# A change to a kernel

A Trainium2 kernel in raw Bass. Each change is traced through the code before it is run; then its result is given, and at the end why.

## The inputs

From the reference program:

~~~python
kernel_name = 'mk_hybrid_d1_jaxref_r8_02cb15'
~~~

The reference program's inputs, by name, type and shape:

~~~text
L0_attn_a_x: float32 [2, 1024, 256]
L0_attn_a_w_qkv: float32 [256, 288]
L0_attn_a_b_qkv: float32 [288]
L0_attn_a_w_fc: float32 [256, 256]
L0_attn_a_b_fc: float32 [256]
L0_attn_b_Wq: float32 [256, 256]
L0_attn_b_Wk: float32 [256, 256]
L0_attn_b_Wv: float32 [256, 256]
L0_attn_b_Wo: float32 [256, 256]
L0_ffn_w12: float32 [8, 256, 256]
L0_ffn_w3: float32 [8, 256, 128]
L0_ffn_router_w: float32 [8, 256]
L0_ffn_expert_bias: float32 [8]
L0_ffn_sw1: float32 [1024, 256]
L0_ffn_sw2: float32 [1024, 256]
L0_ffn_sw3: float32 [256, 1024]
~~~

## The kernel

This version passes the check below. Parts that the changes do not touch are left out, as marked.

~~~python
from contextlib import ExitStack
import numpy as np
import concourse.bass as bass
from concourse import mybir
F32 = mybir.dt.float32
F32R = mybir.dt.float32r
BF16 = mybir.dt.bfloat16
U16 = mybir.dt.uint16
U32 = mybir.dt.uint32
ACT = mybir.ActivationFunctionType
ALU = mybir.AluOpType
AX = mybir.AxisListType
NB, N, E = 2, 1024, 256
H, D = 16, 16
P = 128
T = NB * N
TT = T // P
CH = 512
NCH = T // CH
TC = CH // P
# ... lines 21 to 24 left out
HALF = QT // 2
# ... lines 26 to 30 left out
SPAIRS = (2 * T // P + NEXP) // 2
# ... lines 32 to 37 left out
ITEMS = [(u, 0) for u in range(3)] + [(u, 1) for u in range(3)] + [(u, c) for u in range(3, SHARED) for c in (0, 1)] + \
        [(u, c) for u in range(SHARED) for c in (2, 3)]
OPENING = 3
RANK_AT, FIND_AT = 6, 13
ROUTE_BEHIND = {3: (0,), 4: (1,), 5: (2,), 6: (4, 5), 7: (6,), 13: (7,), 14: (8,), 15: (9,)}
FIND_BEHIND = {8: (0, 1, 2), 9: (3,), 10: (4,), 11: (5,), 12: (6,), 13: (7,)}
FIND = 10
UNIT_IN_ROUTED = 4
EXPERT_BEHIND = {12: 6, 14: 7}
COMBINE_BEHIND = [{18: 3, 19: 3, 20: 3, 21: 1, 22: 3, 23: 3, 24: 1, 25: 1, 26: 1, 27: 3, 28: 3, 29: 3, 30: 3, 31: 1},
                  {**{e: 3 for e in range(18, 28)}, 28: 2}]
STATS_BEHIND = {21: 0, 24: 1}
NORMAL_BEHIND = {25: 0, 26: 1}
TURNED = {27: 0, 28: 1}
ROOTS_BEHIND = 18
WIDTH = 3 * E
# ... lines 54 to 59 stand in the diff
FAR = -32768.0
GROUPS = [(0, 3), (3, 2), (5, 1)]
LOAD_BEHIND = [1, 9, 17]
SBANKS = 3
KM_BANKS = (0, 1, 2)
SU_BANKS = (3, 6, 7)
def score_units():
    units = []
    for qt in range(QT):
        if qt >= HALF:
            units += [(qt, 0, j, 1, CH, False) for j in range(4)]
        width = P * (qt % HALF + 1)
        share = min(4, CH // width)
# ... lines 73 to 78 stand in the diff
BY_HALVES = sorted(BY_KEYS, key=lambda quad: (quad[1], quad[0]))
NQ = len(BY_KEYS)
PIECES = 4 * NQ
HALF_PIECES = 4 * HALF
def quads(s):
    return BY_HALVES if s == 0 else BY_KEYS
def last_of(s, part):
    return max(n for n, (_, a) in enumerate(quads(s)) if a == part)
def queries(s, q):
    kt, part = quads(s)[q]
    return max(CH * part, P * kt), CH * (part + 1)
def quarter(s, q):
    kt, part = quads(s)[q]
    if s == 0 and part:
        return kt % 2, 1 - kt // 2 % 2
    return kt % 2, part
def last_quad(S, q):
    own, former = ([n for n in range(NQ) if quarter(t % STEPS, n) == quarter(S % STEPS, q)] for t in (S, S - 1))
    at = own.index(q)
    if at:
        return NQ * S + own[at - 1]
# ... lines 100 to 105 stand in the diff
    cost = np.array([share * width + P for _, _, _, share, width, _ in SU] + [4 * CH], float)
    through = np.cumsum(cost) / cost.sum()
    behind = [[] for _ in at]
    left = range(BEFORE_PIECES[l], len(SU))
    for i, u in enumerate(left):
        behind[(SECOND_AT[l] - 1) * i // len(left)].append((0, u))
    behind[SECOND_AT[l]] += [(1, 0), (0, NSU - 1)]
    for i in range(AHEAD[l]):
        behind[SECOND_AT[l] + (HALF_PIECES - SECOND_AT[l]) * i // AHEAD[l]].append((1, 1 + i))
    n = HALF_PIECES
    for u in range(1 + AHEAD[l], NSU):
        t = at[SECOND_AT[l]] + (SECOND_BY - at[SECOND_AT[l]]) * (u - AHEAD[l]) / (NSU - 1 - AHEAD[l])
        while at[n] < t - 1e-9:
            n += 1
        behind[n].append((1, u))
    for s in range(2, STEPS):
        for u, t in enumerate(s - 1 - lead + through):
            while at[n] < t - 1e-9 or u > 1 and n < PIECES - 1:
# ... lines 124 to 138 left out
PBUFS = 6
# ... lines 140 to 145 left out
def qkv_index(l, c, m):
    return (l and NCH * len(QKV[0])) + QKV_ORDER[l].index((c, m))
PART_KINDS = [QKV[l][m][0] for l in range(2) for _ in range(NCH) for m in range(SPLIT[l])]
# ... lines 149 to 162 left out
def wait(eng, sem, count):
    if not isinstance(count, int) or count > 0:
        eng.wait_ge(sem, count)
# ... lines 166 to 171 left out
def program(nc, x, w_a, b_a, fc_a, b_fc, w_b, fc_b, w_units, router, ebias, iota, consts, slopes, krows, out):
# ... lines 173 to 178 left out
    inverses = nc.dram_tensor("inverses", (2 * STEPS, 2, 4, CH), F32).ap()
    k_parts = [nc.dram_tensor(f"k_parts{l}", (NB, 3, D, (1, H)[l], N), BF16).ap() for l in range(2)]
    rows = nc.dram_tensor("rows", (T, E), F32).ap()
    outs = nc.dram_tensor("outs", (SLOTS, E), F32).ap()
    rows_v = rows.rearrange("(t p) e -> p t e", p=P)
    outs_v = outs.rearrange("(i a p) e -> i p a e", a=2, p=P)
    with ExitStack() as ctx:
        def sb(name, shape, dt):
            return ctx.enter_context(nc.sbuf_tensor(name, shape, dt))
        def sem(name):
            return ctx.enter_context(nc.semaphore(name))
        xs = sb("xs", [P, TT, E], F32)
        st = sb("st", [P, TT, 6], F32)
        mv = sb("mv", [P, TT, 2], F32)
        ve = sb("ve", [P, TT], F32)
# ... lines 194 to 204 stand in the diff
        bias_fc = sb("bias_fc", [P, E], F32)
        rt_h, rt_l = (sb(f"rt_{n}", [P, KE, P], F32R) for n in "hl")
        ebb = sb("ebb", [P, NEXP], F32)
        steps_in = sb("steps_in", [P, NEXP + TT + 2 * SPAIRS + P + 1], F32)
        iota8, tile_starts, tile_nos = steps_in[:, 0:NEXP], steps_in[:, NEXP:NEXP + TT], steps_in[:, NEXP + TT:NEXP + TT + 2 * SPAIRS]
        columns, own_row = steps_in[:, NEXP + TT + 2 * SPAIRS:-1], steps_in[:, -1:]
        share = sb("share", [P, 2, TT], F32)
        posf = sb("posf", [P, 2, TT], F32)
        pos = sb("pos", [P, 2, TT], U32)
        pos_part = sb("pos_part", [P, 2, 2 * TT], U32)
        pos_partf = sb("pos_partf", [P, 2, 2 * TT], F32)
        source_f = sb("source_f", [P, 2 * SPAIRS], F32)
        source = sb("source", [P, 2 * SPAIRS], U32)
        tail = sb("tail", [P, 2 * SPAIRS, NEXP], F32)
        owner = sb("owner", [P, 2, 2 * SPAIRS], F32)
        offset = sb("offset", [P, 2 * SPAIRS], U32)
        mc = sb("mc", [P, 2, 4, QT], F32)
        mab = sb("mab", [P, 2, 2, 4, HALF], F32)
        nmx = sb("nmx", [32, 2, 3, P], BF16)
        nmr = sb("nmr", [32, P], F32)
        sums = sb("sums", [P, 2, 2, CH // 32], F32)
        kb = 1024
        size = [32 * kb, 32 * kb, 48 * kb, 32 * kb, 8 * kb, 4 * kb, 6 * kb]
        base = [((nc.sbuf_base + 63) // 64) * 64]
        for n in size:
            base.append(base[-1] + n)
        ctx.enter_context(nc.sbuf_tensor("arena", [P, base[-1] - nc.sbuf_base], mybir.dt.uint8))
        def region(r, plan):
            at, found = base[r], []
            for name, shape, dt in plan:
                found.append(nc.alloc_sbuf_tensor_at(name, shape, dt, offset=at))
                at += int(np.prod(shape[1:])) * (2 if dt == BF16 else 4)
            assert at <= base[r] + size[r], (name, at - base[r])
            return found
        (pt,) = region(0, [("pt", [P, 2, 4, N], F32)])
        xt_h, xt_l = region(0, [(f"xt_{n}", [P, KE, T], F32R) for n in "hl"])
        ot, inv = region(1, [("ot", [P, G // 2, T], F32), ("inv", [P, 2, N], F32)])
        yb, yr, hml = region(1, [("yb", [P, 2, CH], F32), ("yr", [P, 2, CH], F32), ("hml", [P, PBUFS, 3, CH], BF16)])
        (wexp_raw,) = region(1, [("wexp_raw", [P, NEXP * WIDTH], F32)])
        (wexp_l,) = region(1, [("wexp_l", [P, NEXP * WIDTH], F32R)])
        at = base[1] + 24 * kb
        sc, sel, eq0, eq1, top, idx = (
            nc.alloc_sbuf_tensor_at(n, [P, TT, NEXP], U32 if n == "idx" else F32, offset=at + 512 * m)
            for m, n in enumerate(("sc", "sel", "eq0", "eq1", "top", "idx")))
        rank, filled, cum, chosen, over = (nc.alloc_sbuf_tensor_at(n, [P, NEXP, TT], F32, offset=at + 3072 + 512 * m)
# ... lines 250 to 255 stand in the diff
        (wu_raw,) = region(2, [("wu_raw", [P, RING, 2, WIDTH], F32)])
        hf, sg = (nc.alloc_sbuf_tensor_at(n, [P, 2, CH], F32, offset=base[2] + (24 + 4 * m) * kb)
                  for m, n in enumerate(("hf", "sg")))
        hh, hl = (nc.alloc_sbuf_tensor_at(n, [P, 2, CH], F32R, offset=base[2] + (32 + 4 * m) * kb)
                  for m, n in enumerate(("hh", "hl")))
        rows_out = nc.alloc_sbuf_tensor_at("rows_out", [P, 3, 2, E], F32, offset=base[2] + 40 * kb)
        in_tile = nc.alloc_sbuf_tensor_at("in_tile", [P, 2 * TT, P], BF16, offset=base[2] + 40 * kb)
        xn2 = nc.alloc_sbuf_tensor_at("xn2", [P, 2, TC, E], F32, offset=base[2] + 40 * kb)
        back = nc.alloc_sbuf_tensor_at("back", [P, GBUFS, E], F32, offset=base[2] + 40 * kb)
        (vp,) = region(3, [("vp", [P, TT, H, 32], F32)])
        wexp_h, rx_h, rx_l = region(3, [("wexp_h", [P, NEXP * WIDTH], F32R), ("rx_h", [P, 2, KE, 2 * P], F32R),
                                        ("rx_l", [P, 2, KE, 2 * P], F32R)])
        at_tile = nc.alloc_sbuf_tensor_at("at_tile", [P, 2 * TT, 2, 2 * SPAIRS], BF16, offset=base[3] + 24 * kb)
        is_tile = nc.alloc_sbuf_tensor_at("is_tile", [P, 2 * TT, 2 * SPAIRS], BF16, offset=base[3] + 29 * kb)
        sg8 = nc.alloc_sbuf_tensor_at("sg8", [NEXP, NCH, CH], F32, offset=base[3] + 24 * kb)
# ... lines 271 to 276 left out
        st_ps = [ctx.enter_context(nc.psum_tensor(f"st_ps{n}", [P, N], F32)) for n in range(2)]
        o_ps = ctx.enter_context(nc.psum_tensor("o_ps", [P, N], F32))
        su_ps = [ctx.enter_context(nc.psum_tensor(f"su_ps{n}", [P, CH], F32)) for n in range(2)]
        bank = [st_ps[0][:, 0:CH], st_ps[0][:, CH:N], st_ps[1][:, 0:CH], st_ps[1][:, CH:N],
                o_ps[:, 0:CH], o_ps[:, CH:N], su_ps[0][:, :], su_ps[1][:, :]]
# ... lines 282 to 284 left out
        const_ready, w_split, ones_set = sem("const_ready"), sem("w_split"), sem("ones_set")
# ... lines 286 to 308 left out
        su_ready, su_used, mc_done, nm_step, nm_done = (sem(n) for n in ("su_ready", "su_used", "mc_done", "nm_step", "nm_done"))
# ... lines 310 to 324 left out
        def first_queries(rows, half):
            return qs[rows, 0, :, :].rearrange("p j n -> p (j n)")[:, 4 * CH * half:4 * CH * half + 4 * CH].rearrange("p (j n) -> p j n", j=4)
        def query_columns(s, rows, j, lo, hi):
            if s == 0:
                return first_queries(rows, lo // CH)[:, j, lo % CH:lo % CH + hi - lo]
            return qs[rows, s % SBANKS, j, lo:hi]
        def exponentials(s, q, lo, hi):
            own, at = quarter(s, q)
            first = CH * (at - quads(s)[q][1])
# ... lines 334 to 346 left out
        def qkv_bank(n):
            first = NCH * len(QKV[0])
            return bank[4 + n % 4] if n < first else bank[(n - first) % 3]
        rank_bank, found_bank = (bank[2 * ((e + 1) % 2)] for e in (RANK_AT, FIND_AT))
        def tr_bank(p, c, k):
            if p == 2:
                return bank[KE * c + k], None
            i = KE * c + k
            if p % 2:
                return bank[i if c < 2 else (6 + k if c == 2 else 2 + k)], None
            return bank[i % 4], i - 4 if i >= 4 else None
# ... lines 358 to 373 left out
        def _(sp):
            for c in range(NCH):
                sp.dma_start(xs[:, TC * c:TC * c + TC, :], x_v[:, TC * c:TC * c + TC, :]).then_inc(x_in[c], 16)
                if c == 0:
                    sp.dma_start(cst[:, :, :], consts).then_inc(const_in, 16)
# ... lines 379 to 388 left out
            def send_parts(l, c):
                for m in range(SPLIT[l]):
# ... lines 391 to 397 left out
                    sp.dma_start(dst[rows * mt:rows * mt + rows, :, CH * late:CH * late + CH],
# ... lines 399 to 418 left out
            def load_gates():
                at = slice(ROWS + ALIBI + 3, ROWS + ALIBI + 3 + GATES)
                r = G % SBANKS
                sp.dma_start(ks[at, r, :, :].bitcast(U16), krows[ALIBI + 3:ALIBI + 3 + GATES, :].unsqueeze(1).to_broadcast([GATES, 4, N])).then_inc(gates_in, 16)
                sp.dma_start(qs[at, r, :, :].bitcast(U16), krows[ALIBI + 3 + GATES:, :].unsqueeze(1).to_broadcast([GATES, 4, N])).then_inc(gates_in, 16)
            def load_half(l, half):
# ... lines 425 to 427 left out
                cols = slice(CH * half, CH * half + CH)
# ... lines 429 to 448 left out
            def gather_sums(S, part):
                sp.wait_ge(ou_done, 2 * S + part + 1)
                sp.dma_start(sums[:, 0, part, :], ou[D * (1 - S % 2):P:32, CH * part:CH * part + CH]).then_inc(sums_in, 16)
            def spread_inverses(S, part):
# ... lines 453 to 457 left out
                for j in range(4):
                    row = 32 * j + D * (S % 2)
                    sp.dma_start(inv[row:row + D, S % 2, CH * part:CH * part + CH],
# ... lines 461 to 557 left out
        def _(pool):
            pool.memset(mhalf[:, :], -0.5).then_inc(ones_set, 1)
            pool.memset(zero[:, :], 0.0).then_inc(ones_set, 1)
            def rstds(p, first=0, end=NCH):
                for c in range(first, end):
                    t = slice(TC * c, TC * c + TC)
                    pool.wait_ge(ln_aggr, TT * p + TC * (c + 1))
                    pool.tensor_scalar(ve[:, t], mv[:, t, 1], EPS, None, ALU.add).then_inc(ln_var, 1)
# ... lines 566 to 575 left out
            def mask_exponentials(l, s):
                S = step_no(l, s)
                for q in range(NQ):
                    kt, _ = quads(s)[q]
                    lo, _ = queries(s, q)
                    if lo == P * kt:
                        if masks_after(l, s):
                            block = exponentials(s, q, lo, lo + P)
                            pool.wait_ge(p_ready, PIECES * S + 4 * q + 4)
                            pool.affine_select(block, block, [[0, 4], [1, P]], ALU.is_ge, 0.0, base=0, channel_multiplier=-1).then_inc(masked, 1)
# ... lines 586 to 593 left out
                        elif s and kt in DIVIDE_BEHIND:
                            divide(l, s - 1, DIVIDE_BEHIND.index(kt))
# ... lines 596 to 607 left out
            def divide(l, s, part):
                b, g = divmod(s, G)
                n0 = N * b + CH * part
                half = slice(CH * part, CH * part + CH)
                pool.wait_ge(inv_in, 64 * (2 * step_no(l, s) + part + 1))
                own = ot[:, g // 2, n0:n0 + CH]
                if g % 2 == 0:
                    pool.tensor_tensor(own, ou[:, half], inv[:, 0, half], ALU.mult).then_inc(ot_done, 1)
                else:
# ... lines 617 to 619 left out
                    pool.tensor_tensor(own, own, ou[:, half], ALU.add).then_inc(ot_done, 1)
            def add_bias(first, end):
                pool.wait_ge(wfc_in, 32)
                for t in range(first, end):
                    pool.wait_ge(xn_done, t + 1)
                    pool.tensor_tensor(xs[:, t, :], xs[:, t, :], bias_fc[:, :], ALU.add).then_inc(bias_added, 1)
# ... lines 626 to 655 left out
            def gather(f):
                for b, count in enumerate(outs_count(SPAIRS * (f + 1))):
                    pool.wait_ge(outs_out[b], count)
                for n in range(2 * TT):
                    t, j = divmod(n, 2)
                    wait(pool, combined, 2 * TT * f + n - GBUFS + 1)
# ... lines 662 to 697 left out
        def _(pe):
            def transpose_chunk(p, c):
# ... lines 700 to 704 left out
                for k in range(KE):
# ... lines 706 to 708 left out
                    for t in range(TC):
                        last = pe.transpose(out_b[:, P * t:P * t + P], normal_rows(p, c)[:, t, P * k:P * k + P], ident)
                    last.then_inc(tr_done, 1)
            def qkv_group(l, c, m):
                kind, mt = QKV[l][m]
                tok = slice(CH * c, CH * c + CH)
# ... lines 715 to 722 left out
                if l == 0:
                    wait(pe, rest_done, n - 3)
# ... lines 725 to 738 left out
            def qkv_a():
                transpose_chunk(0, 0)
                for c in range(NCH):
# ... lines 742 to 752 left out
                    for t in range(TC):
                        last = pe.transpose(bank[4 + n % 4][:, 32 * t:32 * t + 32],
                                            yb[0:32, c % 2, P * t:P * t + P], ident[0:32, 0:32])
                    last.then_inc(vt_done, 1)
            def qkv_b():
                pe.wait_ge(w_split, 6)
                pe.wait_ge(h_done, FS)
                for c, m in QKV_ORDER[1]:
                    if c >= 2 and m == 0:
                        pe.wait_ge(xtl_done, KE * (2 * NCH + c + 1))
                    qkv_group(1, c, m)
                    if (c, m) in TURN_BEHIND:
                        transpose_chunk(2, TURN_BEHIND[c, m])
                    for u in range(*UNITS_BEHIND_GROUP.get((c, m), (0, 0))):
                        query_major(1, 0, u)
                    if (c, m) == FIRST_BEHIND:
                        transpose_half(1, 0)
# ... lines 770 to 776 stand in the diff
                    if l == 0 and s == G:
                        pe.wait_ge(keys_in[1], 16 * (len(GROUPS) + 1))
                if s == 0 and u in (0, FIRST_HALF):
                    pe.wait_ge(half_in[u // FIRST_HALF], 16 * (2 * len(GROUPS) * (l + 1) + l))
                if s == 0 and u == 0:
                    pe.wait_ge(keys_in[0], 16 * (l + 1))
                    if l:
                        pe.wait_ge(xtl_done, KE * (2 * NCH + NCH))
                if l == 0 and s == 0 and u in (1, 2):
                    pe.wait_ge(rest_done, split_index(0, NCH - 1, u) + 1)
                out_b = bank[SU_BANKS[n % len(SU_BANKS)]]
                wait(pe, su_used, n - len(SU_BANKS) + 1)
                rows = ROWS + l * ALIBI
                for a in range(share):
# ... lines 791 to 798 stand in the diff
                S = step_no(l, 0)
                if half:
                    pe.wait_ge(mc_done, S + 1)
                else:
                    pe.wait_ge(su_used, unit_base(S) + FIRST_HALF)
                if l == 0 and half == 0:
                    pe.wait_ge(vc_done, NCH)
                if l and half == 0:
                    pe.wait_ge(xtl_done, KE * (2 * NCH + NCH))
                pe.transpose(bank[4 + half][0:16, 0:P], mab[:, 1, half, :, :].rearrange("p j t -> p (j t)"), ident).then_inc(turned_half, 1)
            def transpose_maxima(l, s):
                S = step_no(l, s)
                n = unit_base(S) + NSU - 1
                pe.wait_ge(mc_done, S + 1)
                pe.wait_ge(su_used, n - len(SU_BANKS) + 1)
                pe.transpose(bank[SU_BANKS[n % len(SU_BANKS)]][0:32, 0:P], mc[:, S % 2, :, :].rearrange("p j t -> p (j t)"), ident).then_inc(su_ready, 1)
            def key_major(l, s, q, j):
# ... lines 816 to 822 left out
                wait(pe, p_ready, n - len(KM_BANKS) + 1)
# ... lines 824 to 826 left out
                diagonal = lo == P * kt and not masks_after(l, s)
                last = pe.matmul(bank[KM_BANKS[n % len(KM_BANKS)]][:, lo - CH * part:hi - CH * part], key_stack(l, s)(j)[0:rows, P * kt:P * kt + P],
                                 query_columns(s, slice(0, rows), j, lo, hi), start=True, stop=not diagonal)
                if diagonal:
                    last = pe.matmul(bank[KM_BANKS[n % len(KM_BANKS)]][:, lo - CH * part:lo - CH * part + P], identb, mask_k, start=False, stop=True)
                last.then_inc(st_ready, 1)
            def values(l, s, q):
# ... lines 834 to 836 left out
                if kt == 0:
                    wait(pe, ou_done, 2 * S - 1 + part)
# ... lines 839 to 847 left out
            def attention(l):
# ... lines 849 to 856 left out
                for n in range(PIECES * STEPS):
# ... lines 858 to 865 left out
                    for ahead, u in UNITS_BEHIND[l][n]:
                        if u < len(SU):
# ... lines 868 to 876 left out
            def output_projection(l, tt):
                n, t = divmod(TT * l + tt, 2)
                if tt == 0:
                    pe.wait_ge(wfc_in, 16 * (l + 2))
                    pe.wait_ge(su_used, unit_base(STEPS * (l + 1)))
# ... lines 882 to 885 left out
                for i in range(G // 2):
                    last = pe.matmul(bank[6 + n % 2][:, E * t:E * t + E], ot[:, i, P * tt:P * tt + P], wfc[:, i, :],
# ... lines 888 to 890 left out
            def route(f, c):
# ... lines 892 to 895 left out
                tok = slice(CH * c, CH * c + CH)
                split_product(pe, bank[4 + c], [(rt_h[:, k, :], rt_l[:, k, :], xt_h[:, k, tok], xt_l[:, k, tok])
                                                for k in range(KE)]).then_inc(rt_done, 1)
            def transpose_scores(f):
                pe.wait_ge(sig_done, NCH * (f + 1))
                for t in range(TT):
                    last = pe.transpose(bank[6][:, NEXP * t:NEXP * t + NEXP], sg8[:, t // TC, P * (t % TC):P * (t % TC) + P], ident[0:NEXP, 0:NEXP])
# ... lines 903 to 926 left out
            def up(f, e):
# ... lines 928 to 930 left out
                _, r = unit_turn(f, m)
                tok = slice(CH * c, CH * c + CH)
# ... lines 933 to 936 left out
                wait(pe, h_done, s - 1)
# ... lines 938 to 947 left out
                for a, ready in enumerate((g_ready, u_ready)):
                    split_product(pe, bank[2 * (e % 2) + a], [
                        (wu[:, r, 0, E * a + P * k:E * a + P * k + P], wu[:, r, 1, E * a + P * k:E * a + P * k + P],
                         xt_h[:, k, tok], xt_l[:, k, tok]) for k in range(KE)]).then_inc(ready, 1)
            def down(f, e):
                s = FS * f + e
                u, c = ITEMS[e]
                _, r = unit_turn(f, unit_of(e))
# ... lines 956 to 964 left out
                for t in range(TC):
                    ts = slice(P * t, P * t + P)
                    out_b = bank[4 + 2 * (c % 2) + t // 2][:, E * (t % 2):E * (t % 2) + E]
# ... lines 968 to 975 left out
            def count_ranks(f):
# ... lines 977 to 979 left out
                pe.matmul(rank_bank[:, 0:TT * NEXP], before_it, taken, start=True, stop=True)
                pe.matmul(rank_bank[:, TT * NEXP:2 * TT * NEXP], all_ones, taken, start=True, stop=True).then_inc(rank_done, 1)
# ... lines 982 to 988 left out
            def routed(f):
                at = {}
                def turn_rows(i):
# ... lines 992 to 997 left out
                    for a in range(2):
                        for k in range(KE):
                            last = pe.transpose(bank[n % 2][:, 2 * P * k + P * a:2 * P * k + P * a + P],
                                                rows_in[:, n % RPAIRS, a, P * k:P * k + P], ident)
                    last.then_inc(rtr_done, 1)
                def up_rows(i):
# ... lines 1004 to 1008 left out
                    _, (at[2 * i], at[2 * i + 1]) = nc.values_load_multi_w_load_instructions(
                        offset[0:1, 2 * i:2 * i + 2], [mybir.EngineType.PE], min_val=0, max_val=WIDTH * (NEXP - 1),
                        skip_runtime_bounds_check_because="VectorE takes the minimum with the last expert's place", bass_reorder=False)
                    pe.wait_ge(rxl_done, n + 1)
                    wait(pe, rh_done, n - 1)
                    for a in range(2):
                        ts = slice(P * a, P * a + P)
                        w = at[2 * i + a]
                        last = split_product(pe, bank[2 + n % 2][:, E * a:E * a + E], [
# ... lines 1018 to 1020 left out
                def turn_hidden(i):
# ... lines 1022 to 1027 left out
                    for a in range(2):
                        last = pe.transpose(bank[4 + n % 2][:, P * a:P * a + P], rh[:, n % 2, a, :], ident)
                    last.then_inc(rht_done, 1)
                def down_rows(i):
# ... lines 1032 to 1037 left out
                    for a in range(2):
                        ts = slice(P * a, P * a + P)
                        w = at.pop(2 * i + a)
                        last = split_product(pe, bank[6 + n % 2][:, E * a:E * a + E], [
# ... lines 1042 to 1070 left out
            pe.wait_ge(const_ready, 3)
# ... lines 1072 to 1081 left out
        def _(act):
            def x_hi(p, c):
                for k in range(KE):
                    n = KE * (NCH * p + c) + k
                    act.wait_ge(tr_done, n + 1)
                    act.copy(xt_h[:, k, CH * c:CH * c + CH], tr_bank(p, c, k)[0]).then_inc(xth_done, 1)
            def qkv(l):
# ... lines 1089 to 1091 left out
                for c, m in QKV_ORDER[l]:
# ... lines 1093 to 1095 left out
                    src = qkv_bank(n)
                    if kind == "v":
                        act.wait_ge(vp_set, 1)
                        tt = TC * c + 2 * mt
                        values = src.rearrange("p (t g o m) -> p t g o m", t=2, o=2, m=4 * D)
                        for t in range(2):
                            for odd in range(2):
                                dst = vp[:, tt + t, :, D * odd:D * odd + D].rearrange("p (g o j) d -> p g o j d", o=2, j=4)
                                last = act.copy(dst[:, :, odd, :, :],
                                                values[:, t, :, odd, :].rearrange("p g (j d) -> p g j d", d=D))
                        last.then_inc(values_taken, 1)
                    else:
                        y = split_index(l, c, m)
                        bias = {"bias": bias_a[:, m:m + 1]} if l == 0 else {}
                        wait(act, parts_out[y % PBUFS], 16 * (y // PBUFS))
                        act.activation(hml[:, y % PBUFS, part_slot(y, 0), :], src, ACT.Identity, **bias).then_inc(high_done, 1)
                        if kind == "kv":
                            wait(act, vt_done, c - 1)
                            act.activation(yb[0:32, c % 2, :], src[0:32, :], ACT.Identity, bias=bias_a[0:32, m:m + 1]).then_inc(kv_copied, 1)
# ... lines 1115 to 1123 left out
            def middle(y):
                act.wait_ge(rest_done, y + 1)
                act.copy(hml[:, y % PBUFS, 1, :], yr[:, y % 2, :]).then_inc(mid_done, 1)
# ... lines 1127 to 1140 left out
            def attention(l):
                def take_output(S, part):
                    act.wait_ge(pv_done, NQ * S + 1 + last_of(S % STEPS, part))
                    wait(act, ot_done, 2 * S + part - 1)
                    act.copy(ou[:, CH * part:CH * part + CH], o_ps[:, CH * part:CH * part + CH]).then_inc(ou_done, 1)
                for s in range(STEPS):
                    S = step_no(l, s)
                    for n in range(PIECES):
# ... lines 1149 to 1155 left out
                        act.activation(exponentials(s, q, lo, hi)[:, j, :], bank[KM_BANKS[i % len(KM_BANKS)]][:, lo - CH * part:hi - CH * part], ACT.Exp,
                                       scale=1 / np.sqrt(D)).then_inc(p_ready, 1)
                        if 1 <= s < STEPS - 2 and n in LOAD_BEHIND:
                            load_stack(l, s + 2, LOAD_BEHIND.index(n))
# ... lines 1160 to 1164 left out
            def route(f, first, end):
                for c in range(first, end):
                    act.wait_ge(rt_done, NCH * f + c + 1)
                    act.activation(sg8[:, c, :], bank[4 + c][0:NEXP, :], ACT.Sigmoid).then_inc(sig_done, 1)
            def gate(f, e):
                s = FS * f + e
                act.wait_ge(g_ready, s + 1)
                wait(act, h_done, s - 1)
                act.activation(sg[:, e % 2, :], bank[2 * (e % 2)], ACT.Silu).then_inc(silu_done, 1)
                if f == 0 and e in TURNED:
                    x_hi(2, TURNED[e])
            def high(f, e):
                s = FS * f + e
                act.wait_ge(h_done, s + 1)
                wait(act, down_done, s - 1)
                act.copy(hh[:, e % 2, :], hf[:, e % 2, :]).then_inc(hh_done, 1)
# ... lines 1181 to 1194 left out
            def routed(f):
                def rows_high(i):
                    n = SPAIRS * f + i
                    act.wait_ge(rtr_done, n + 1)
                    wait(act, rup_done, n - 1)
                    act.copy(rx_h[:, n % 2, :, :].rearrange("p k m -> p (k m)"), bank[n % 2]).then_inc(rxh_done, 1)
                def gate_rows(i):
                    n = SPAIRS * f + i
                    act.wait_ge(rup_done, n + 1)
                    wait(act, rh_done, n - 1)
                    act.activation(rsg[:, n % 2, :, :], bank[2 + n % 2].rearrange("p (a g m) -> p a g m", a=2, g=2)[:, :, 0, :],
                                   ACT.Silu).then_inc(rsilu_done, 1)
                def hidden_high(i):
                    n = SPAIRS * f + i
                    act.wait_ge(rht_done, n + 1)
                    wait(act, rdown_done, n - 1)
                    act.copy(rh_h[:, n % 2, :], bank[4 + n % 2][:, 0:2 * P]).then_inc(rhh_done, 1)
                def take_rows(i):
                    n = SPAIRS * f + i
                    act.wait_ge(rdown_done, n + 1)
                    wait(act, outs_out[n % 3], 16 * (n // 3))
                    act.copy(rows_out[:, n % 3, :, :].rearrange("p a e -> p (a e)"), bank[6 + n % 2]).then_inc(ry_done, 1)
# ... lines 1217 to 1233 left out
            def unit_high(f, n):
                turn, r = unit_turn(f, n)
                act.wait_ge(unit_in[r], 16 * (turn + 1))
                act.copy(wu[:, r, 0, :], wu_raw[:, r, 1, :]).then_inc(unit_high_done, 1)
            def expert_high(f, e):
                cols = slice(WIDTH * e, WIDTH * e + WIDTH)
                act.wait_ge(wexp_in[e], 16 * (f + 1))
                act.copy(wexp_h[:, cols], wexp_raw[:, cols]).then_inc(exp_high_done, 1)
            def unit_item(f, e):
                gate(f, e)
                high(f, e)
                if e in EXPERT_BEHIND:
                    expert_high(f, EXPERT_BEHIND[e])
                if e % 2 and RING <= (e + 3) // 2 < 2 * SHARED and e != 2 * SHARED - 1:
                    unit_high(f, (e + 3) // 2)
            def feed_forward(f):
                for e in range(OPENING, 2 * SHARED):
                    unit_item(f, e)
                routed(f)
                for e in range(2 * SHARED, FS):
                    unit_item(f, e)
            act.wait_ge(ones_set, 2)
# ... lines 1256 to 1262 stand in the diff
            act.copy(wp_h[:, :, 0:3 * P], wraw[:, :, 0:3 * P]).then_inc(w_split, 1)
            act.wait_ge(bias_in, 16)
            for l in range(2):
                qkv(l)
                attention(l)
                between(l)
                feed_forward(l)
        @block.vector
        def _(dve):
            def stats(p, c):
                if p == 0:
                    dve.wait_ge(x_in[c], 16)
                elif p % 2:
                    dve.wait_ge(fc_added, TT // 2 * (p // 2) + 2 * (c + 1))
                else:
# ... lines 1278 to 1284 left out
            def normalise(p, c):
                dve.wait_ge(ln_rstd, NCH * p + c + 1)
                if p % 2 == 0 or c < 2:
                    wait(dve, tr_done, KE * (NCH * p + c - 1))
# ... lines 1289 to 1292 left out
            def lows(p, c):
                for k in range(KE):
                    n = KE * (NCH * p + c) + k
                    dve.wait_ge(xth_done, n + 1)
                    dve.tensor_tensor(xt_l[:, k, CH * c:CH * c + CH], tr_bank(p, c, k)[0],
                                      xt_h[:, k, CH * c:CH * c + CH].bitcast(F32), ALU.subtract).then_inc(xtl_done, 1)
            def split(l, c, m):
                y = split_index(l, c, m)
                src, high = qkv_bank(qkv_index(l, c, m)), hml[:, y % PBUFS, part_slot(y, 0), :]
# ... lines 1302 to 1304 left out
                wait(dve, parts_done, y - 1)
                if l == 0:
                    dve.scalar_tensor_tensor(yr[:, y % 2, :], src, bias_a[:, m:m + 1], high, ALU.add, ALU.subtract).then_inc(rest_done, 1)
                else:
                    dve.tensor_tensor(yr[:, y % 2, :], src, high, ALU.subtract).then_inc(rest_done, 1)
            def take_values(c):
                n = qkv_index(0, c, 0)
                dve.wait_ge(vt_done, c + 1)
                src = bank[4 + n % 4][:, 0:32 * TC].rearrange("p (t m) -> p t m", m=32)[:, :, D:32]
                dve.tensor_copy(vp[:, TC * c:TC * c + TC, 0, 0:D], src)
                dve.tensor_copy(vp[:, TC * c:TC * c + TC, 4, D:32], src).then_inc(vc_done, 1)
# ... lines 1316 to 1364 left out
                split(1, 2, 2)
                maxima(1, 0, 4, 6)
                split(1, 2, 3)
                maxima(1, 0, 6, FIRST_HALF + 1)
                half_parts(1, 0)
                maxima(1, 0, FIRST_HALF + 1, 14)
                split(1, 3, 0)
                maxima(1, 0, 14, 17)
                split(1, 3, 1)
                maxima(1, 0, 17, 20)
                split(1, 3, 2)
                maxima(1, 0, 20, 23)
                split(1, 3, 3)
                maxima(1, 0, 23, NSU - 1)
            def maxima(l, s, first, end):
# ... lines 1380 to 1386 stand in the diff
                if s == 0 and qt < HALF:
                    to = mab[:, 1, 0, j0:j0 + share, qt]
                elif qt < HALF:
# ... lines 1390 to 1397 stand in the diff
                dve.scalar_tensor_tensor(nmr[rows, :], src, -1.0, nmx[rows, a, 0, :], ALU.mult, ALU.subtract).then_inc(taken, 1)
                dve.wait_ge(taken, count)
                dve.tensor_copy(nmx[rows, a, 1, :], nmr[rows, :]).then_inc(nm_step, 1)
                dve.wait_ge(nm_step, 2 * done)
                dve.tensor_tensor(nmx[rows, a, 2, :], nmr[rows, :], nmx[rows, a, 1, :], ALU.subtract).then_inc(nm_done, 1)
            def half_parts(l, half):
                S = step_no(l, 0)
                if half:
                    dve.wait_ge(su_used, unit_base(S) + NSU - 1)
                    dve.tensor_tensor(mab[:, 1, 1, :, :], mab[:, 0, 0, :, :], mab[:, 0, 1, :, :], ALU.max).then_inc(mc_done, 1)
                    maximum(l, 1, 0)
                dve.wait_ge(turned_half, 2 * l + half + 1)
                negative_parts(bank[4 + half][0:16, 0:P], slice(0, 16), half, half_taken, 2 * l + half + 1, maxima_count(l, 0, half))
            def maxima_parts(l, s):
                S = step_no(l, s)
                n = unit_base(S) + NSU - 1
                a = S % 2
                dve.wait_ge(su_used, n)
                dve.tensor_tensor(mc[:, a, :, HALF:QT], mab[:, a, 0, :, :], mab[:, a, 1, :, :], ALU.max).then_inc(mc_done, 1)
                dve.wait_ge(su_ready, n + 1)
                negative_parts(bank[SU_BANKS[n % len(SU_BANKS)]][0:32, 0:P], slice(0, 32), a, su_used, n + 1, maxima_count(l, s, 0))
# ... lines 1419 to 1421 left out
            def divide_last(l, part):
                n0 = N * (NB - 1) + CH * part
                half = slice(CH * part, CH * part + CH)
# ... lines 1425 to 1427 left out
                own = ot[:, G // 2 - 1, n0:n0 + CH]
                dve.tensor_tensor(ou[:, half], ou[:, half], inv[:, 1, half], ALU.mult).then_inc(odd_done, 1)
                dve.wait_ge(odd_done, 2 * l + part + 1)
                dve.tensor_tensor(own, own, ou[:, half], ALU.add).then_inc(ot_done, 1)
# ... lines 1432 to 1447 left out
            def add_projection(l, q):
# ... lines 1449 to 1453 left out
                dve.tensor_tensor(pair, bank[6 + n % 2], pair, ALU.add).then_inc(fc_added, 1)
            def between(l):
# ... lines 1456 to 1484 left out
                dve.tensor_copy(sc[:, :, :].rearrange("p t e -> p (t e)"), bank[6][:, 0:TT * NEXP]).then_inc(rt_used, 1)
            def route(f, stage):
# ... lines 1487 to 1494 left out
                if stage == 0:
                    dve.wait_ge(router_in, 32)
                    dve.wait_ge(rt_used, f + 1)
                    dve.tensor_tensor(sel[:, :, :], sc[:, :, :], each(ebb[:, :]), ALU.add).then_inc(rt_step, 1)
# ... lines 1499 to 1506 left out
                if stage == 2:
# ... lines 1508 to 1513 left out
                    dve.tensor_tensor(by_token(chosen[:, :, :]), eq0[:, :, :], eq1[:, :, :], ALU.add).then_inc(rt_step, 1)
# ... lines 1515 to 1519 left out
                if stage == 4:
                    dve.wait_ge(rank_used, f + 1)
                    dve.tensor_tensor_scan(cum[:, :, :].rearrange("p e t -> p (e t)"), all_ones, filled[:, :, :].rearrange("p e t -> p (e t)"),
                                           0.0, ALU.mult, ALU.add).then_inc(rt_step, 1)
                    dve.tensor_reduce(few[:, 0, :], filled[:, :, :], AX.X, ALU.add).then_inc(rt_step, 1)
# ... lines 1525 to 1529 left out
                if stage == 5:
                    dve.wait_ge(rt_step, done)
                    dve.tensor_reduce(few[:, 2, :], over[:, :, :], AX.X, ALU.add).then_inc(rt_step, 1)
                    dve.tensor_tensor(cum[:, :, :], cum[:, :, :], filled[:, :, :], ALU.subtract).then_inc(rt_step, 1)
                    dve.wait_ge(rt_step, done + 2)
                    dve.tensor_tensor_scan(few[:, 3, :], all_ones[:, 0:NEXP], few[:, 2, :], 0.0, ALU.mult, ALU.add).then_inc(rt_step, 1)
                    dve.tensor_tensor(cum[:, :, :], cum[:, :, :], rank[:, :, :], ALU.add).then_inc(rt_step, 1)
# ... lines 1537 to 1541 left out
                    dve.tensor_tensor(cum[:, :, :], cum[:, :, :], few[:, 5, :].unsqueeze(2).to_broadcast([P, NEXP, TT]), ALU.add).then_inc(rt_step, 1)
                done += 7
                if stage == 6:
# ... lines 1545 to 1548 left out
                    dve.tensor_reduce(posf[:, 0, :], sel[:, :, :], AX.X, ALU.add).then_inc(rt_step, 1)
                    dve.tensor_reduce(posf[:, 1, :], top[:, :, :], AX.X, ALU.add).then_inc(rt_step, 1)
# ... lines 1551 to 1553 left out
                if stage == 7:
# ... lines 1555 to 1557 left out
                    dve.tensor_reduce(ssum[:, 0, :], eq0[:, :, :], AX.X, ALU.add).then_inc(rt_step, 1)
                    dve.tensor_reduce(ssum[:, 1, :], eq1[:, :, :], AX.X, ALU.add).then_inc(rt_step, 1)
                done += 4
                if stage == 8:
# ... lines 1562 to 1564 left out
                    dve.tensor_reduce(owner[:, 0, :], tail[:, :, :], AX.X, ALU.add).then_inc(rt_step, 1)
# ... lines 1566 to 1568 left out
                    dve.tensor_copy(offset[:, :], owner[:, 1, :]).then_inc(owner_done, 1)
                done += 3
                if stage == 9:
                    dve.wait_ge(rt_step, done)
                    dve.tensor_tensor(ssum[:, 2, :], ssum[:, 0, :], ssum[:, 1, :], ALU.add).then_inc(rt_step, 1)
                    dve.wait_ge(rt_step, done + 1)
                    dve.tensor_scalar(ssum[:, 3, :], ssum[:, 2, :], 1e-9, None, ALU.add).then_inc(rt_step, 1)
# ... lines 1576 to 1578 left out
                    dve.tensor_tensor(share[:, :, :], ssum[:, 0:2, :], ssum[:, 2, :].unsqueeze(1).to_broadcast([P, 2, TT]), ALU.mult).then_inc(rt_step, 1)
            def hidden(f, e):
# ... lines 1581 to 1584 left out
                wait(dve, hl_done, s - 1)
                dve.tensor_tensor(hf[:, a, :], bank[2 * a + 1], sg[:, a, :], ALU.mult).then_inc(h_done, 1)
# ... lines 1587 to 1590 left out
            def find(f, stage):
# ... lines 1592 to 1605 left out
                if stage in (2, 3, 5, 6):
                    quarter = (2, 3, 5, 6).index(stage)
# ... lines 1608 to 1621 left out
                if stage == 7:
# ... lines 1623 to 1625 left out
                    dve.scalar_tensor_tensor(source_f[:, :], found_bank[:, 2 * SPAIRS:4 * SPAIRS], float(P), source_f[:, :],
                                             ALU.mult, ALU.add).then_inc(found_used, 1)
                    dve.wait_ge(found_used, f + 1)
                    dve.tensor_copy(source[:, :], source_f[:, :]).then_inc(source_done, 1)
            def unit_low(f, n):
                _, r = unit_turn(f, n)
# ... lines 1632 to 1649 left out
            def add_shared(f, c):
# ... lines 1651 to 1653 left out
                for half in range(2):
# ... lines 1655 to 1660 left out
                    dve.tensor_tensor(rows, bank[4 + 2 * r + half], rows, ALU.add).then_inc(shared_added, 1)
            def combine(f, n):
# ... lines 1663 to 1669 left out
                wait(dve, combined, m)
                dve.scalar_tensor_tensor(xs[:, t, :], back[:, n % GBUFS, :], share[:, j, t:t + 1], xs[:, t, :], ALU.mult, ALU.add).then_inc(combined, 1)
            def routed(f):
                def rows_low(i):
                    n = SPAIRS * f + i
                    dve.wait_ge(rxh_done, n + 1)
                    wait(dve, rup_done, n - 1)
                    high = rx_h[:, n % 2, :, :].rearrange("p k m -> p (k m)").bitcast(F32)
                    dve.tensor_tensor(rx_l[:, n % 2, :, :].rearrange("p k m -> p (k m)"), bank[n % 2], high, ALU.subtract).then_inc(rxl_done, 1)
                def gated(i):
                    n = SPAIRS * f + i
                    dve.wait_ge(rsilu_done, n + 1)
                    wait(dve, rht_done, n - 1)
                    dve.tensor_tensor(rh[:, n % 2, :, :], bank[2 + n % 2].rearrange("p (a g m) -> p a g m", a=2, g=2)[:, :, 1, :],
                                      rsg[:, n % 2, :, :], ALU.mult).then_inc(rh_done, 1)
                def hidden_low(i):
                    n = SPAIRS * f + i
                    dve.wait_ge(rhh_done, n + 1)
                    wait(dve, rdown_done, n - 1)
                    dve.tensor_tensor(rh_l[:, n % 2, :], bank[4 + n % 2][:, 0:2 * P], rh_h[:, n % 2, :].bitcast(F32), ALU.subtract).then_inc(rhl_done, 1)
# ... lines 1690 to 1700 left out
            def feed_forward(f):
# ... lines 1702 to 1705 left out
                for e in range(2 * SHARED, FS):
# ... lines 1707 to 1711 left out
                    for _ in range(COMBINE_BEHIND[f].get(e, 0)):
                        combine(f, taken)
                        taken += 1
            qkv_a()
            attention(0)
            between(0)
            feed_forward(0)
            qkv_b()
            attention(1)
            between(1)
            feed_forward(1)
            add_shared(1, 2)
            add_shared(1, 3)
def parts_of(a):
    found = []
    for _ in range(3):
        bits = a.astype(np.float32).view(np.uint32) & 0xFFFF0000
        found.append((bits >> 16).astype(np.uint16))
        a = a - bits.view(np.float32)
# ... lines 1731 to 1742 stand in the diff
    n = np.arange(N, dtype=np.float32)
    high = parts_of(np.floor(n / 8) * 8)[0]
    low = parts_of(n % 8)[0]
    one = parts_of(np.ones(N, np.float32))[0]
    group = np.arange(N) // (N // GATES)
    keys = (group == np.arange(GATES)[:, None]).astype(np.float32)
    queries_behind = np.where(np.arange(GATES)[:, None] > group, np.float32(FAR), np.float32(0))
    krows = np.concatenate([np.stack([high] * 3 + [low] * 3 + [one] * 3), parts_of(keys)[0], parts_of(queries_behind)[0]])
    counts = np.concatenate([np.arange(NEXP), P * np.arange(TT), np.arange(2 * SPAIRS), np.arange(P)]).astype(np.float32)
    iota = np.concatenate([np.broadcast_to(counts, (P, len(counts))), p[:, None].astype(np.float32)], 1)
    return c, slopes, krows, iota
def kernel(**inputs):
    import concourse.bacc as bacc
    from concourse.bass_utils import run_bass_kernel_spmd
    def get(name):
        return np.asarray(inputs["L0_" + name])
# ... lines 1759 to 1761 left out
    w_a = np.concatenate([w_qkv[:, E:], w_qkv[:, :P - 2 * D], by_dim(w_qkv[:, :E])], 1)
    b_a = np.concatenate([b_qkv[E:], b_qkv[:P - 2 * D], by_dim(b_qkv[:E])]).reshape(3, P).T
# ... lines 1764 to 1766 left out
    w_b = np.concatenate([by_dim(get("attn_b_Wq").T), by_dim(get("attn_b_Wk").T), get("attn_b_Wv").T], 1)
    router = np.zeros((E, P), np.float32)
    router[:, :NEXP] = get("ffn_router_w").T
    def unit_weights(gate, upw, down):
        def rows(w):
            return w.T.reshape(KE, P, P).transpose(1, 0, 2).reshape(P, E)
        return np.concatenate([rows(gate), rows(upw), down.T], 1)
    def expert_weights(w12, w3):
        return np.concatenate([w12.T.reshape(KE, P, E).transpose(1, 0, 2).reshape(P, KE * E), w3.T], 1)
# ... lines 1776 to 1779 left out
    arrays = {
        "x": get("attn_a_x"), "w_a": w_a, "b_a": b_a, "fc_a": fc_a, "b_fc": get("attn_a_b_fc"), "w_b": w_b, "fc_b": fc_b,
        "w_units": np.stack(units), "router": router, "ebias": get("ffn_expert_bias"), "iota": iota,
# ... lines 1783 to 1785 left out
    arrays = {f"{k}_dram": np.ascontiguousarray(v) for k, v in arrays.items()}
# ... lines 1787 to 1791 left out
~~~

## The check

Each version is built for the chip and then run in the instruction-level simulator with its race detector on. The run must end, and the outputs must be finite and agree with the reference within bounds. A version can fail by a data race, a semaphore race, a deadlock, NaN or inf, wrong values, a read of memory that it has not written, or a refusal by the build. The simulator fills memory that was never written with NaN and refuses most reads of bytes that still belong to an earlier tile.

## Change 1, to the kernel above

~~~diff
--- before.py
+++ after.py
@@ -54,6 +54,7 @@
 ROUTE = 2 * TT + 32
 EPS = 1e-5
 NEG = -1e30
+LEAST = -3e38
 ROWS = 96
 ALIBI = 6
 GATES = 16
@@ -73,6 +74,9 @@
         units += [(qt, qt // HALF, j, share, width, True) for j in range(0, 4, share)]
     return units
 SU = score_units()
+def by_matmul(u):
+    _, _, _, share, _, diagonal = SU[u]
+    return diagonal and share > 1
 NSU = len(SU) + 1
 FIRST_HALF = sum(qt < HALF for qt, *_ in SU)
 BY_KEYS = [(kt, part) for kt in range(QT) for part in range(kt // HALF, 2)]
@@ -100,6 +104,12 @@
     return NQ * (S - 1) + former[-1] if S else None
 def unit_base(S):
     return NSU * S - len(range(0, S, STEPS))
+ADDED = [u for u in range(len(SU)) if SU[u][5] and not by_matmul(u)]
+def added_before(S, u):
+    at = ADDED.index(u) - 2
+    if at >= 0:
+        return unit_base(S) + ADDED[at] + 1
+    return unit_base(S - 1) + ADDED[at] + 1 if S else 0
 def units_behind_pieces(l, lead):
     work = np.array([[queries(s, n // 4)[1] - queries(s, n // 4)[0] + P for n in range(PIECES)] for s in range(STEPS)], float)
     at = (np.arange(STEPS)[:, None] + np.cumsum(work, 1) / work.sum(1)[:, None]).flatten()
@@ -194,11 +204,11 @@
         rstd = sb("rstd", [P, TT], F32)
         zero = sb("zero", [P, 1], F32)
         mhalf = sb("mhalf", [P, TC], F32)
-        cst = sb("cst", [P, 5, P], F32)
-        before_it, all_ones = cst[:, 3, :], cst[:, 4, :]
-        ident = cst[:, 0, :]
+        cst = sb("cst", [P, 8, P], F32)
+        later_keys = cst[:, 0:4, :].rearrange("p a m -> p (a m)")
+        ident, before_it, all_ones = cst[:, 4, :], cst[:, 6, :], cst[:, 7, :]
         cstb = sb("cstb", [P, 3, P], BF16)
-        identb, mask_q, mask_k = cstb[:, 0, :], cstb[:, 1, :], cstb[:, 2, :]
+        mask_q, identb, mask_k = cstb[:, 0, :], cstb[:, 1, :], cstb[:, 2, :]
         bias_a = sb("bias_a", [P, 3], F32)
         wp_h, wp_l = (sb(f"wp_{n}", [P, KE, 768], F32R) for n in "hl")
         wfc = sb("wfc", [P, G // 2, E], F32)
@@ -250,6 +260,7 @@
                                          for m, n in enumerate(("rank", "filled", "cum", "chosen", "over")))
         idf, ssum = (nc.alloc_sbuf_tensor_at(n, shape, F32, offset=at + 5632 + 256 * m)
                      for m, (n, shape) in enumerate((("idf", [P, TT, 2]), ("ssum", [P, 4, TT]))))
+        unread = [nc.alloc_sbuf_tensor_at(f"unread{n}", [P, CH], F32, offset=base[1] + (28 + 2 * n) * kb) for n in range(2)]
         few = nc.alloc_sbuf_tensor_at("few", [P, 6, NEXP], F32, offset=at + 6144)
         qs, ks = region(2, [(f"{n}s", [P, SBANKS, 4, N], BF16) for n in "qk"])
         (wu,) = region(2, [("wu", [P, RING, 2, WIDTH], F32R)])
@@ -770,7 +781,7 @@
             def key_stack(l, s):
                 return (lambda j: ks[:, s // G, 0, :]) if l == 0 else (lambda j: ks[:, s % SBANKS, j, :])
             def query_major(l, s, u):
-                qt, half, j0, share, width, diagonal = SU[u]
+                qt, half, j0, share, width, _ = SU[u]
                 n = unit_base(step_no(l, s)) + u
                 if s and u == 0:
                     pe.wait_ge(stk_in[s % SBANKS], stk_count(l, s))
@@ -791,8 +802,8 @@
                     c0 = a * width
                     last = pe.matmul(out_b[:, c0:c0 + width], query_columns(s, slice(0, rows), j0 + a, P * qt, P * qt + P),
                                      key_stack(l, s)(j0 + a)[0:rows, CH * half:CH * half + width],
-                                     start=True, stop=not diagonal)
-                    if diagonal:
+                                     start=True, stop=not by_matmul(u))
+                    if by_matmul(u):
                         last = pe.matmul(out_b[:, c0 + width - P:c0 + width], identb, mask_q, start=False, stop=True)
                 last.then_inc(su_ready, 1)
             def transpose_half(l, half):
@@ -1256,7 +1267,7 @@
             act.activation(vp[:, :, 0:H // 2, :].rearrange("p t (o j) d -> p t o j d", o=2)[:, :, :, 0, :],
                            mhalf[:, 0:1].unsqueeze(2).unsqueeze(3).to_broadcast([P, TT, 2, 32]), ACT.Identity, scale=-2.0).then_inc(ones_set, 1)
             act.wait_ge(const_in, 16)
-            act.copy(cstb[:, :, :], cst[:, 0:3, :]).then_inc(const_ready, 1)
+            act.copy(cstb[:, :, :], cst[:, 3:6, :]).then_inc(const_ready, 1)
             act.wait_ge(const_ready, 1)
             act.copy(mc[:, 0, 0, 0:1], cst[:, 0, 0:1]).then_inc(const_ready, 2)
             act.wait_ge(wraw_in, 16)
@@ -1380,7 +1391,7 @@
                 for u in range(first, end):
                     maximum(l, s, u)
             def maximum(l, s, u):
-                qt, half, j0, share, width, _ = SU[u]
+                qt, half, j0, share, width, diagonal = SU[u]
                 S = step_no(l, s)
                 n = unit_base(S) + u
                 dve.wait_ge(su_ready, n + 1)
@@ -1390,8 +1401,12 @@
                     to = mc[:, S % 2, j0:j0 + share, qt]
                 else:
                     to = mab[:, S % 2, half, j0:j0 + share, qt - HALF]
-                dve.tensor_reduce(to, bank[SU_BANKS[n % len(SU_BANKS)]][:, 0:share * width].rearrange("p (j k) -> p j k", j=share),
-                                  AX.X, ALU.max).then_inc(su_used, 1)
+                src = bank[SU_BANKS[n % len(SU_BANKS)]][:, 0:share * width]
+                if diagonal and not by_matmul(u):
+                    wait(dve, su_used, added_before(S, u))
+                    dve.tensor_tensor_reduce(unread[ADDED.index(u) % 2][:, 0:width], src, later_keys[:, CH - width:CH], 1.0, LEAST, ALU.add, ALU.max, to).then_inc(su_used, 1)
+                else:
+                    dve.tensor_reduce(to, src.rearrange("p (j k) -> p j k", j=share), AX.X, ALU.max).then_inc(su_used, 1)
             def negative_parts(src, rows, a, taken, count, done):
                 dve.tensor_scalar(nmx[rows, a, 0, :], src, -1.0, None, ALU.mult).then_inc(nm_step, 1)
                 dve.wait_ge(nm_step, 2 * done - 1)
@@ -1731,12 +1746,12 @@
     return found
 def shape_constants():
     p = np.arange(P)
-    c = np.zeros((P, 5, P), np.float32)
-    c[p, 0, p] = 1
-    c[:, 1, :] = np.where(p[None, :] > p[:, None], NEG, 0)
-    c[:, 2, :] = np.where(p[:, None] > p[None, :], NEG, 0)
-    c[:, 3, :] = p[:, None] < p[None, :]
-    c[:, 4, :] = 1
+    c = np.zeros((P, 8, P), np.float32)
+    c[:, 3, :] = np.where(p[None, :] > p[:, None], NEG, 0)
+    c[p, 4, p] = 1
+    c[:, 5, :] = np.where(p[:, None] > p[None, :], NEG, 0)
+    c[:, 6, :] = p[:, None] < p[None, :]
+    c[:, 7, :] = 1
     slope = (0.5 ** (np.arange(1, H + 1, dtype=np.float32) * 8.0 / H)).astype(np.float32)
     s = np.stack(parts_of(4 * slope) * 2)
     slopes = np.ascontiguousarray(np.broadcast_to(s[:, :, None], (ALIBI, H, N)))
~~~

### Trace

1. Hunks in order.
 - `LEAST = -3e38`.
 - `by_matmul(u)`: diagonal and `share > 1`.
 - `ADDED` and `added_before`: a count on `su_used`.
 - `cst` grows from 5 to 8 planes and is reordered; `later_keys` views planes 0 to 3; `cstb` is reordered.
 - `unread`: two [P, 512] F32 tensors at 28 and 30 KiB of region 1.
 - `query_major`: the mask matmul runs only for `by_matmul(u)`.
 - `act.copy(cstb, cst[:, 3:6, :])`.
 - `maximum`: some units use `tensor_tensor_reduce` into `unread` and `to`.
 - `shape_constants`: new plane order.

2. Unit list. QT is 8 and HALF is 4. Widths 128, 256, 384, 512 give shares 4, 2, 1, 1, so a quarter has 1+2+4+4 = 11 diagonal units. For qt 0 to 3 these are units 0 to 10. For qt 4 to 7, four non-diagonal units come before each group: 11-14 and 15; 16-19 and 20-21; 22-25 and 26-29; 30-33 and 34-37. So `len(SU)` is 38 and NSU is 39. `ADDED` is 3..10, 26..29, 34..37, sixteen entries, an even count.

3. Does the PE still close each group? For unit 0, `stop=not by_matmul(u)` is False and the mask matmul follows with `stop=True`. For unit 3, `stop=True` and no mask follows. For unit 11, non-diagonal, `stop` is True. `last` is the final matmul in each case, so `su_ready` still rises once per unit. PE and DVE choose by the same predicate: mask on PE when `by_matmul`, on DVE when `diagonal and not by_matmul(u)`. No diagonal unit goes unmasked.

4. Does the mask fall on the right columns? `later_keys[:, CH - width:CH]` at width 384 is columns 128..511: planes 1 and 2, zero, then plane 3. At width 512 it is planes 0 to 3. Plane 3 holds `NEG` where key > query, and the removed matmul acted on the unit's last 128 columns, `c0 + width - P`. The partition is the query, matching `p[:, None]`. The values are the former mask_q values. Placement agrees.

5. Do the other views follow? `cst[:, 3:6]` is query mask, identity, key mask; `cstb` names 0, 1, 2 are `mask_q, identb, mask_k`. `ident` is plane 4, `before_it` 6, `all_ones` 7, and the host writes 4, 6 and 7 to match. `act.copy(mc[:, 0, 0, 0:1], cst[:, 0, 0:1])` now copies zeros instead of identity; that location is overwritten by `maximum` for qt 0 before use. The DMA moves all of `cst[:, :, :]`, with the host array also (P, 8, P). The dram declaration is in left-out lines.

6. Who orders the DVE's read of `later_keys` after the load? SP raises `const_in`; ACT waits `const_in` at 16 and raises `const_ready`; PE waits `const_ready` at 3 before its program; `maximum` waits `su_ready` at n + 1. That chain reaches the DVE before unit 3's read.

7. Is the new instruction legal? Input 0 is a PSUM bank and input 1 is SBUF. The Trainium skill's PSUM page allows one PSUM tensor input to a VectorE instruction, so this form is within it. Both inputs and `unread[...][:, 0:width]` are [P, width], F32. `to` is `mc[:, S % 2, j0:j0 + 1, qt]` or the `mab` form, [P, 1]. The arguments read as scale 1.0, initial value -3e38, add, then max; -3e38 is finite in fp32 and below -1e30. The builder's own signature is not printed; the positional order is consistent with an output, two inputs, scale, seed, two operators and an accumulator.

8. Do `unread` writes collide with one another? Buffers alternate by index. Unit 3 (index 0) at S = 0 waits 0, a no-op; unit 4 likewise. Unit 5 (index 2) waits `unit_base(0) + 4` = 4, meaning units 0..3 done. Unit 26 (index 8) waits on ADDED[6] = 9, so 10. Unit 37 (index 15) waits on ADDED[13] = 35, so 36. At S = 1 the base is 39 - 1 = 38; unit 3 waits `unit_base(0) + 36 + 1` = 37, covering unit 36, the last user of buffer 0; unit 4 waits 38 through ADDED[-1] = 37.

9. Could those waits hang or be miscounted? `su_used` rises on the DVE alone in the printed lines: one per unit, plus one in `maxima_parts`. The first step of a layer has no `maxima_parts`, and `unit_base` subtracts it. `maximum(l, 1, 0)` is taken inside `half_parts(l, 1)`, after unit 37 of step 0, so counts stay in order. Each wait names an earlier DVE instruction, so it cannot block for ever.

10. Whose bytes lie at 28 to 32 KiB of region 1? `ot` and `inv` take 16 + 8 = 24 KiB. `yb`, `yr`, `hml` take 4 + 4 + 18 = 26 KiB. `wexp_raw` and `wexp_l` end at 24 KiB. Routing tensors overlap: `cum` 28, `chosen` 28.5, `over` 29, `idf` 29.5, `ssum` 29.75, `few` 30 KiB. Could routing be alive? The DVE runs `attention(0)`, `between(0)`, `feed_forward(0)`, `qkv_b`. Layer 0's last unread writes are followed by `dve.wait_ge(su_used, n)` in `maxima_parts`, so route's writes come after them. Layer 1's first unit comes after `feed_forward(0)`, whose `combine` uses the separate `share`; PE's rank product feeds `rank_done`, and stage 4 waits `rank_used`. Nothing printed reads `unread`, so no value is taken through it from another tensor's bytes. Left-out lines 271 to 276 may place others here; they are not printed.

11. Space. `cst` grows by 1,536 bytes, and the total is near the limit. Persistent tensors: 17,044 through `mhalf`, then cst 4,096, cstb 768, bias_a 12, wp 12,288, wfc 2,048, bias_fc 1,024, rt 2,048, ebb 32, steps_in 772, share/posf/pos 384, pos parts 512, sources 320, tail 1,280, owner 320, offset 160, mc and mab 512, nmx 1,536, nmr 512, sums 256: 45,924. The arena is 162 KiB, 165,888. The sum is 211,812, against about 212,992 usable by the skill's SBUF page. About 1,180 bytes remain, before small padding and the starting base. It fits, narrowly.

12. Are readers of `to` still ordered? `transpose_half` waits `su_used` at `unit_base + 11`; `maxima_parts` waits all 38; `half_parts(l, 1)` waits `unit_base + NSU - 1`. The increment sits on the reduce itself.

13. Weighing. No fault followed from the printed lines. The riskiest new access is the `unread` write over routing scratch; `wait(dve, su_used, added_before(S, u))` orders it after the earlier `unread` writes of its buffer, and the `su_used` wait of `maxima_parts` puts route's writes after it. The remaining doubts are the narrow space total and the operand form of `tensor_tensor_reduce`. The forecast is that the version passes.

Verdict before the run: it passes the check (chance of passing: 80 in 100).

### Result

The version passed the check. It also gave the right result on a Trainium2 chip.

## Why change 1 passed

A near version failed with a data race:

~~~text
RaceCondition: Single-core race (core 0)
WRITE(unread_72) without proper synchronization with prior op WRITE(unread_72) which is DVE instruction #80, but this WRITE is only synchronized with DVE instructions through #78.
Prior Instruction I-15807 : DVE TENSOR_TENSOR_REDUCE_ADD_MAX wait:S[su_ready]>=4 out=[dt.float32@unread_72_set:[[512, 128], [1, 384]], dt.float32@mab_set+34:[[64, 128], [4, 1]]] in=[dt.float32@st_ps1_set+512:[[1024, 128], [1, 384]], dt.float32@cst_set+128:[[1024, 128], [1, 384]], -300000000000000000000000000000000000000, 1] isa_opcode=174 verify=True op_name=TENSOR_TENSOR_REDUCE_ADD_MAX rd1_en=True subdim=0 shape=CustomDveShape.TTSS imm2=0.0 row=1 perf_max=0 stateful=False 
[cut]
~~~

From that version to this one:

~~~diff
--- before.py
+++ after.py
@@ -105,4 +105,10 @@
 def unit_base(S):
     return NSU * S - len(range(0, S, STEPS))
+ADDED = [u for u in range(len(SU)) if SU[u][5] and not by_matmul(u)]
+def added_before(S, u):
+    at = ADDED.index(u) - 2
+    if at >= 0:
+        return unit_base(S) + ADDED[at] + 1
+    return unit_base(S - 1) + ADDED[at] + 1 if S else 0
 def units_behind_pieces(l, lead):
     work = np.array([[queries(s, n // 4)[1] - queries(s, n // 4)[0] + P for n in range(PIECES)] for s in range(STEPS)], float)
@@ -255,5 +261,5 @@
         idf, ssum = (nc.alloc_sbuf_tensor_at(n, shape, F32, offset=at + 5632 + 256 * m)
                      for m, (n, shape) in enumerate((("idf", [P, TT, 2]), ("ssum", [P, 4, TT]))))
-        unread = nc.alloc_sbuf_tensor_at("unread", [P, CH], F32, offset=base[1] + 28 * kb)
+        unread = [nc.alloc_sbuf_tensor_at(f"unread{n}", [P, CH], F32, offset=base[1] + (28 + 2 * n) * kb) for n in range(2)]
         few = nc.alloc_sbuf_tensor_at("few", [P, 6, NEXP], F32, offset=at + 6144)
         qs, ks = region(2, [(f"{n}s", [P, SBANKS, 4, N], BF16) for n in "qk"])
@@ -1398,5 +1404,6 @@
                 src = bank[SU_BANKS[n % len(SU_BANKS)]][:, 0:share * width]
                 if diagonal and not by_matmul(u):
-                    dve.tensor_tensor_reduce(unread[:, 0:width], src, later_keys[:, CH - width:CH], 1.0, LEAST, ALU.add, ALU.max, to).then_inc(su_used, 1)
+                    wait(dve, su_used, added_before(S, u))
+                    dve.tensor_tensor_reduce(unread[ADDED.index(u) % 2][:, 0:width], src, later_keys[:, CH - width:CH], 1.0, LEAST, ALU.add, ALU.max, to).then_inc(su_used, 1)
                 else:
                     dve.tensor_reduce(to, src.rearrange("p (j k) -> p j k", j=share), AX.X, ALU.max).then_inc(su_used, 1)
~~~

The change could most easily break where one `tensor_tensor_reduce` follows another on the vector engine. Each must write a full [P, width] result that no printed line reads, and these units are often consecutive: 3 to 10, 26 to 29 and 34 to 37.

The near version gave them all one `unread`, with no wait on the former writer. Its message shows a `WRITE(unread_72)` that is ordered only through DVE #78 while the prior write is #80. That prior op waits `S[su_ready]>=4`, has width 384 and writes `mab` at offset 34, which is `mab[:, 1, 0, 0, 2]`. It is therefore unit 3 at S = 0. The second writer is cut off; it is likely unit 4.

The passing version alternates `unread[ADDED.index(u) % 2]` and issues `wait(dve, su_used, added_before(S, u))`. Unit 4 takes the other buffer, and unit 5 waits for 4, which unit 3's increment supplies. Across steps, unit 3 at S = 1 waits for 37, which is unit 36's count.

The deciding rule comes from the message: two writes to the same bytes of one buffer on this engine need a wait or an explicit drain between them, and queue order does not count. The Trainium skill states the like for a same-engine read after write, not for two writes. The near version on a chip: not run.

The trace in hindsight. Step 8 decided it: it asked whether `unread` writes collide and ran the alternation and the waits across both the unit and the step boundary. Its counts 4, 10, 36, 37 and 38 recount correctly. The sum of 211,812 bytes in step 11 also recounts.

Step 10 rested partly on left-out lines: the call to `maxima_parts` in the last step, the routing stages and the placements it names as unprinted. Step 9 likewise takes from left-out calls that a layer's first step has no `maxima_parts`. Step 11 assumed no further allocation and an unknown starting base.

The result settles the space doubt and the operand form of `tensor_tensor_reduce`, which the near version's message also shows with seed -3e38 and scale 1.

To carry over. When a fused vector reduction must also write a full-size result that nobody reads, check that each write to that scratch waits for its previous writer on the same engine, including the first units of the next step.
